# A change to a kernel

A Trainium2 kernel in raw Bass. Each change is traced through the code before it is run; then its result is given, and at the end why.

## The inputs

From the reference program:

~~~python
kernel_name = 'mk_seq_postln_d1_jaxref_r8_218c4b'
~~~

The reference program's inputs, by name, type and shape:

~~~text
L0_attn_x: float32 [16, 256, 128]
L0_attn_ln0_w: float32 [128]
L0_attn_ln0_b: float32 [128]
L0_attn_ln1_w: float32 [128]
L0_attn_ln1_b: float32 [128]
L0_attn_ln2_w: float32 [128]
L0_attn_ln2_b: float32 [128]
L0_attn_time_decay: float32 [128]
L0_attn_time_first: float32 [128]
L0_attn_tmk: float32 [128]
L0_attn_tmv: float32 [128]
L0_attn_tmr: float32 [128]
L0_attn_Wk: float32 [128, 128]
L0_attn_Wv: float32 [128, 128]
L0_attn_Wr: float32 [128, 128]
L0_attn_Wo: float32 [128, 128]
L0_attn_cmk: float32 [128]
L0_attn_cmr: float32 [128]
L0_attn_Wfk: float32 [512, 128]
L0_attn_Wfr: float32 [128, 128]
L0_attn_Wfv: float32 [128, 512]
L0_ffn_Ws1: float32 [128, 512]
L0_ffn_bs1: float32 [512]
L0_ffn_Ws2: float32 [256, 128]
L0_ffn_bs2: float32 [128]
L0_ffn_We1: float32 [12, 128, 768]
L0_ffn_be1: float32 [12, 768]
L0_ffn_We2: float32 [12, 384, 128]
L0_ffn_be2: float32 [12, 128]
L0_ffn_Wr: float32 [128, 12]
L0_ffn_br: float32 [12]
~~~

## The kernel

This version passes the check below. Parts that the changes do not touch are left out, as marked.

~~~python
import concourse.bass as bass
from concourse import mybir
from contextlib import ExitStack
def build(nc, x, out, vecs, rows, sqw, wfk, wfv, wrt, ws1, ws2, we1, we2, be1, be2, bs2):
    F32, BF16 = mybir.dt.float32, mybir.dt.bfloat16
    I32, U32 = mybir.dt.int32, mybir.dt.uint32
    ALU = mybir.AluOpType
    ACT = mybir.ActivationFunctionType
    AX = mybir.AxisListType
    ds = bass.ds
    B, T, C = x.shape
    P = 128
    N = B * T
    NT = N // P
    CT = 4
    CH = NT // CT
    W = CT * P
    SQ = W // T
    E = we1.shape[0]
    HR = we2.shape[1]
    HK = HR // P
    H1 = 2 * HR
    HF = wfk.shape[1] // P
    HS = ws2.shape[0] // P
    K = 2
    SLOTS = K * N
    TILES = (SLOTS + E * (P - 1)) // P
    U = 5
    XB, YO = 2 * U, 2 * U
# ... lines 30 to 33 left out
    UNUSED = TILES - SLOTS // P
    PADS = E + UNUSED
    EX = E + 1
# ... lines 37 to 42 stand in the diff
    unused_v = dispatch[E * REGION:, :].rearrange("(i p) c -> p i c", p=P)
    pad_rows = nc.dram_tensor("pad_rows", (E * P, RW), F32, kind="Internal").ap()
    pad_rows_v = pad_rows.rearrange("(i p) c -> p i c", p=P)
    routed = nc.dram_tensor("routed_rows", (SLOTS + PADS * P, C), F32, kind="Internal").ap()
    routed_v = routed[0:SLOTS, :].rearrange("(k n p t) c -> p k n t c", p=P, k=K, t=CT)
    ctx = ExitStack()
    with ctx:
        def sb(name, shape, dt=F32):
            return ctx.enter_context(nc.sbuf_tensor(name, shape, dt))
# ... lines 52 to 76 left out
        be1_sb = sb("be1_sb", [E, H1])
        ones_row = sb("ones_row", [1, E])
        of_expert = sb("of_expert", [EX, TILES])
        tile_bias = sb("tile_bias", [P, H1 // P, TILES])
# ... lines 81 to 87 left out
        ident = sb("ident", [P, P])
# ... lines 89 to 91 left out
        lane_f = sb("lane_f", [P, P])
# ... lines 93 to 97 left out
        base_tile = sb("base_tile", [P, E])
        run = sb("run", [P, E])
        ntl = sb("ntl", [P, EX])
        low_p = sb("low_p", [P, 1])
        word_c = sb("word_c", [P, 1])
        code_c = sb("code_c", [P, 1])
        code_b = sb("code_b", [EX, P])
        keep_first = sb("keep_first", [P, E])
        keep_i = sb("keep_i", [P, E], I32)
        ones_ex = sb("ones_ex", [P, EX])
# ... lines 108 to 122 left out
        wait_here = sb("wait_here", [1, 1])
        lg = sb("lg", [P, NT, E])
# ... lines 125 to 130 stand in the diff
        z0 = tmp("z0", [P, CT, C])
        z0w = tmp("z0w", [P, CT, C])
# ... lines 133 to 137 left out
        both = {n: tmp(f"both{n}", [P, CT, 2]) for n in "012"}
# ... lines 139 to 160 left out
        kf = tmp("kf", [P, HF, W])
        th2 = tmp("th2", [P, W])
        x2c = tmp("x2c", [P, W])
        s13 = tmp("s13", [P, CT, C])
        x3c = tmp("x3c", [P, CT, C])
# ... lines 166 to 193 stand in the diff
        goes = [sb(f"goes{b}", [P, U, 2]) for b in range(DB)]
# ... lines 195 to 210 left out
        banks = [ctx.enter_context(nc.psum_tensor(f"bank{i}", [P, 512], F32)) for i in range(8)]
        pk, pv, pr, pT, pf0, pf1, pkv, po = banks
        pf = (pf0, pf1)
        s = {}
        for n in ("w_loaded rows_loaded turned_sign mix_w_ready x_loaded consts pool_consts edges scaled "
                  "bn0 bn1 bn2 bn3 pow0 pow1 pow2 pow3 nmr0 nmr1 nmr2 nmr3 "
                  "z0_ready z0w_ready x0_ready z1_ready hT_psum hT_ready k_ready v_ready r_ready "
                  "pp_ready delta_ready gaps_ready exp_ready ev_ready states_ready rec_ready s13_ready y_half nd_ready den_half den_ready th_ready yT_ready "
# ... lines 219 to 229 stand in the diff
            s2[n] = sem("e_" + n)
# ... lines 231 to 233 left out
        y_loaded = [sem(f"y_loaded{m}") for m in range(CH)]
        stored = sem("stored")
        LAST_B = len(BATCH) - 1
# ... lines 237 to 243 stand in the diff
            return pkv if j and c >= EARLY else pv
        fin = [banks[c][:, :].rearrange("p (n c) -> p n c", c=C) for c in range(CH)]
# ... lines 246 to 248 left out
        def attention_sync(sp):
# ... lines 250 to 259 left out
            sp.wait_ge(s["pads_built"], 1)
            for to, lo, hi in ((pad_rows_v, 0, E), (unused_v, E, PADS)):
                sp.dma_start(to[:, :, 0:C], zero_row.unsqueeze(1).to_broadcast([P, hi - lo, C])).then_inc(s["pads_written"], 16)
                sp.dma_start(to[:, :, C:RW], pad_cols[:, lo:hi, :]).then_inc(s["pads_written"], 16)
# ... lines 264 to 277 left out
        def chosen(v, b):
            nv = nc.vector
            lo, hi = BATCH[b][0] * CT, BATCH[b][1] * CT
            m = hi - lo
            def routed_by(ins):
                routed_ops[0] += 1
                ins.then_inc(s["route"], 1)
                v.wait_ge(s["route"], routed_ops[0])
            v.wait_ge(s["logits_ready"], BATCH[b][1])
            for k, of in enumerate((lg[:, lo:hi, :], lg2[:, 0:m, :])):
                found = rows_all[:, lo:hi, CODE] if k == 0 else which[:, 0:m]
                routed_by(nv.tensor_reduce(top[k][:, 0:m], of, AX.X, ALU.max))
                routed_by(nv.tensor_tensor(eq[:, 0:m, :], of, over(top[k][:, 0:m], E), ALU.is_equal))
                routed_by(nv.tensor_tensor(eq[:, 0:m, :], eq[:, 0:m, :], under(keep_first[:, :], m), ALU.mult))
                routed_by(nv.tensor_reduce(found, eq[:, 0:m, :], AX.X, ALU.max))
                routed_by(nv.tensor_tensor(pick[k][:, 0:m, :], under(keep_first[:, :], m), over(found, E), ALU.is_equal))
                if k == 0:
                    routed_by(nv.scalar_tensor_tensor(lg2[:, 0:m, :], pick[0][:, 0:m, :], -1e30, of, ALU.mult, ALU.add))
            nv.tensor_tensor(fall[:, 0:m], top[1][:, 0:m], top[0][:, 0:m], ALU.subtract).then_inc(s["fall_ready"], 1)
            nv.tensor_tensor(sel[:, BT - m:BT, :], pick[0][:, 0:m, :], pick[1][:, 0:m, :], ALU.add).then_inc(s["chosen"], 1)
        def placed(v, b, ps):
            nv = nc.vector
            lo, hi = BATCH[b][0] * CT, BATCH[b][1] * CT
            m = hi - lo
            def routed_by(ins):
                routed_ops[0] += 1
                ins.then_inc(s["route"], 1)
                v.wait_ge(s["route"], routed_ops[0])
            v.wait_ge(s["rel_ready"], b + 1)
            routed_by(nv.tensor_scalar(total[:, 0:m], rel[:, 0:m], 1.0, None, ALU.add))
            routed_by(nv.reciprocal(rows_all[:, lo:hi, W0], total[:, 0:m]))
            routed_by(nv.tensor_tensor(w_second[:, 0:m], rel[:, 0:m], rows_all[:, lo:hi, W0], ALU.mult))
            nv.tensor_tensor(rows_all[:, lo:hi, DW], w_second[:, 0:m], rows_all[:, lo:hi, W0], ALU.subtract)
            v.wait_ge(s["prefix_ready"], b + 1)
            routed_by(nv.tensor_tensor(eq[:, 0:m, :], ps[:, 0:m * E].rearrange("p (n e) -> p n e", e=E), under(run[:, :], m), ALU.add))
            nv.tensor_tensor(run[:, :], run[:, :], ps[:, m * E:(m + 1) * E], ALU.add)
            for k in range(K):
                last = nv.tensor_tensor(pick[k][:, 0:m, :], pick[k][:, 0:m, :], eq[:, 0:m, :], ALU.mult)
            routed_by(last)
            for k in range(K):
                last = nv.tensor_reduce(slot[:, k, 0:m], pick[k][:, 0:m, :], AX.X, ALU.add)
            routed_by(last)
            nv.tensor_copy(slot_i[:, :, lo:hi], slot[:, :, 0:m]).then_inc(s["slots_ready"], 1)
        def fallen(a, b):
            m = (BATCH[b][1] - BATCH[b][0]) * CT
            a.wait_ge(s["fall_ready"], b + 1)
            nc.scalar.activation(rel[:, 0:m], fall[:, 0:m], ACT.Exp, scale=1.0 / TAU).then_inc(s["rel_ready"], 1)
        def prefixes(t, b, ps):
            nt = nc.tensor
            m = (BATCH[b][1] - BATCH[b][0]) * CT
            t.wait_ge(s["chosen"], b + 1)
# ... lines 329 to 334 left out
            last.then_inc(s["prefix_ready"], 1)
        def scatter_rows(g, first, last):
            ng = nc.gpsimd
            for i in range(first, last):
                n, k = i // K, i % K
                for b, (lo, hi) in enumerate(BATCH):
# ... lines 341 to 347 stand in the diff
            nv = nc.vector
# ... lines 349 to 387 left out
            def number_rows():
                v.wait_ge(s["iotas"], 1)
                nv.tensor_copy(pad_cols[:, :, TOKEN - C], pad_i[:, :]).then_inc(s["pads_built"], 1)
# ... lines 391 to 398 left out
                nv.tensor_scalar(code_c[:, :], part_f[:, :], -1.0, float(E), ALU.mult, ALU.add).then_inc(s["scaled"], 1)
                v.wait_ge(s["scaled"], 4)
                nv.scalar_tensor_tensor(word_c[:, :], part_f[:, :], 16.0 * (REGION // P), low_p[:, :], ALU.mult, ALU.add)
                nv.tensor_scalar(code_b[:, :], lane_f[0:EX, :], 0.0, code_c[0:EX, 0:1], ALU.mult, ALU.add).then_inc(s["scaled"], 1)
# ... lines 403 to 424 left out
            def stats3(c):
                after(v, "nmr3", c)
                v.wait_ge(s["x3_ready"], c + 1)
                stats("3", x3c, c)
# ... lines 429 to 437 left out
            def gaps(c):
# ... lines 439 to 442 left out
                nv.scalar_tensor_tensor(by_sequence(gap[:, 1, :]), by_sequence(pk[:, :]), col(FIRST), pp[:, :, 0:T],
                                        ALU.add, ALU.subtract).then_inc(s["delta_ready"], 1)
# ... lines 445 to 451 left out
            def states(c):
                after(v, "nd_ready", c)
                v.wait_ge(s["ev_ready"], c + 1)
                for q in range(SQ):
                    at = slice(q * T, (q + 1) * T)
# ... lines 457 to 460 left out
            def carried(c):
                after(v, "yT_ready", c)
                v.wait_ge(s["states_ready"], c + 1)
                for n in range(2):
                    last = nv.tensor_tensor(by_sequence(nd[:, n, :]), ab[:, n, :, 0:T], by_sequence(old_in_output), ALU.mult)
# ... lines 466 to 484 left out
            def x3(c):
                v.wait_ge(s["th2_ready"], c + 1)
                v.wait_ge(s["kv_ready"], c + 1)
                after(v, "x3_ready", c)
                nv.scalar_tensor_tensor(x2c[:, :], th2[:, :], 1.0, pkv[:, :], ALU.add, ALU.mult).then_inc(s["x2_step"], 1)
                v.wait_ge(s["x2_step"], c + 1)
                v.wait_ge(s["s13_ready"], c + 1)
                after(v, "xn_ready", c)
                nv.scalar_tensor_tensor(x3c[:, :, :].rearrange("p n c -> p (n c)"), x2c[:, :], 0.5,
                                        s13[:, :, :].rearrange("p n c -> p (n c)"),
                                        ALU.mult, ALU.add).then_inc(s["x3_ready"], 1)
            def logits(c):
                v.wait_ge(s["logits_psum"], c + 1)
                nv.tensor_tensor(lg[:, ds(c * CT, CT), :], pT[:, 0:CT * E].rearrange("p (n e) -> p n e", e=E),
                                 br_sb.unsqueeze(1).to_broadcast([P, CT, E]), ALU.add).then_inc(s["logits_ready"], 1)
            done = [0]
            def tiled_by(ins):
                done[0] += 1
                ins.then_inc(s2["tiles_step"], 1)
                v.wait_ge(s2["tiles_step"], done[0])
            def shared_act(c, j):
                v.wait_ge(s2["sh_up"], c * HS + j + 1)
                v.wait_ge(s2["sh_gelu"], c * HS + j + 1)
                if j == 0:
                    after2(v, "sh_out", c)
                nv.scalar_tensor_tensor(ash[:, j, :], up_bank(c, j)[:, :], col(BS1 + j), gsh[:, j, :], ALU.add,
                                        ALU.mult).then_inc(s2["sh_act"], 1)
            def shared_take(c):
                if c == 0:
                    v.wait_ge(s["bias_loaded"], 16)
# ... lines 515 to 555 stand in the diff
            one_over(1); output(1); stats1(4); weigh_v(2); states(2); stats2(1); maximum(3); carried(2); gaps(3)
            stats0(6); x3(0); stats3(0); mix(1); one_over(2); output(2); stats1(5); weigh_v(3); stats0(7)
            stats2(2); states(3); maximum(4); carried(3); gaps(4); x3(1); mix(2); stats3(1); one_over(3)
            logits(0); output(3); weigh_v(4); states(4); stats2(3); carried(4); maximum(5); stats1(6); gaps(5)
            one_over(4); x3(2); mix(3); stats3(2); logits(1); stats1(7); output(4); chosen(v, 0); weigh_v(5)
            stats2(4); states(5); logits(2); maximum(6); carried(5); gaps(6); x3(3); mix(4); stats3(3)
            placed(v, 0, pT[:, PT_PREFIX]); one_over(5); output(5); weigh_v(6); stats2(5)
            states(6); maximum(7); carried(6); gaps(7); x3(4); mix(5); stats3(4); one_over(6); output(6)
# ... lines 564 to 573 stand in the diff
            na = nc.scalar
            def decays():
                a.wait_ge(s["w_loaded"], 5 * 16)
                na.activation(dec[:, 5:6], col(DECAY), ACT.Exp).then_inc(s["consts"], 1)
# ... lines 578 to 620 left out
            def by_channel(c):
                a.wait_ge(s["xnT_psum"], c + 1)
                na.activation(xnT_all[:, ds(c * W, W)], pT[:, :], ACT.Copy).then_inc(s["xnT_ready"], 1)
            def below(c):
# ... lines 625 to 627 left out
                na.activation(below_m[:, :, :], gap[:, :, :], ACT.Relu).then_inc(s["gaps_ready"], 1)
            def factors(c):
# ... lines 630 to 632 left out
                na.activation(e_minus[:, :, :], below_m[:, :, :], ACT.Exp, scale=-1.0).then_inc(s["exp_ready"], 1)
            def x1(c):
# ... lines 635 to 637 left out
                na.activation(x1c[:, :, :], po[:, :].rearrange("p (n c) -> p n c", c=C), ACT.Copy).then_inc(s["x1_ready"], 1)
            def gate(c):
                a.wait_ge(s["r_ready"], c + 1)
                after(a, "y_half", c)
                na.activation(th[:, :], pr[:, :], ACT.Tanh, scale=0.5).then_inc(s["th_ready"], 1)
            def gate2(c):
                a.wait_ge(s["r2_ready"], c + 1)
                after(a, "x2_step", c)
                na.activation(th2[:, :], pr[:, :], ACT.Tanh, scale=0.5).then_inc(s["th2_ready"], 1)
            def relu(c, j):
                a.wait_ge(s["fk_ready"], c * HF + j + 1)
                if j == 0:
                    after(a, "kv_ready", c)
                na.activation(kf[:, j, :], pf[j % 2][:, :], ACT.Relu).then_inc(s["relu_done"], 1)
            def square(c, j):
                a.wait_ge(s["relu_done"], c * HF + j + 1)
                na.activation(kf[:, j, :], kf[:, j, :], ACT.Square).then_inc(s["sq_act"], 1)
            def shared_gelu(c, j):
# ... lines 656 to 665 stand in the diff
            relu(0, 1); gate(2); square(0, 0); relu(0, 2); x1(1); square(0, 2); relu(0, 3); square(0, 1)
            square(0, 3); norm1(4); norm2(1); below(3); affine2(1); affine2k(1); factors(3); gate2(1)
# ... lines 668 to 679 left out
            shared_gelu(0, 0); gate(7); norm3(5); shared_gelu(0, 1); relu(6, 0); relu(6, 1); by_channel(5)
            square(6, 0); relu(6, 2); square(6, 1); relu(6, 3); x1(7); square(6, 2); square(6, 3); norm2(7)
            gate2(6); affine2(7); affine2k(7); shared_gelu(1, 0); fallen(a, 2); relu(7, 0); square(7, 0)
            relu(7, 1); square(7, 1); relu(7, 2); square(7, 2); relu(7, 3); square(7, 3); norm3(6)
            shared_gelu(1, 1); gate2(7); by_channel(6); shared_gelu(2, 0); shared_gelu(2, 1)
# ... lines 685 to 691 stand in the diff
            ng.tensor_tensor(nm[:, :], mv_[:, :, 0], minus4[:, :], ALU.mult).then_inc(step, 1)
# ... lines 693 to 696 left out
        def attention_gpsimd(g):
            ng = nc.gpsimd
            ng.memset(ident[:, :], 0.0).then_inc(s["pool_consts"], 1)
# ... lines 700 to 711 left out
            def deviation(c, n):
                g.wait_ge(s["bn" + n], c * 2 + 2)
                after(g, ("z0_ready", "z1_ready", "z2_ready", "xn_ready")[int(n)], c)
                if n == "3":
                    over_deviation(g, veps[n], negm3, rstd[n], nmr3, mv[n], s["pow" + n], c, s["nmr" + n])
                else:
                    ng.tensor_tensor(veps[n][:, :], mv[n][:, :, 1], eps4[:, :], ALU.add).then_inc(s["pow" + n], 1)
                    g.wait_ge(s["pow" + n], c * 2 + 1)
                    ng.tensor_tensor(rstd[n][:, :], veps[n][:, :], half[:, :], ALU.pow).then_inc(s["pow" + n], 1)
                    g.wait_ge(s["pow" + n], c * 2 + 2)
                    ng.tensor_tensor(both[n][:, :, :], mv[n][:, :, 0:3:2], over(rstd[n][:, :], 2), ALU.mult).then_inc(s["nmr" + n], 1)
# ... lines 723 to 730 left out
            def shift0(c):
                g.wait_ge(s["z0w_ready"], c + 1)
                if c == CH - 1:
                    g.wait_ge(s["pads_written"], 4 * 16)
                ng.tensor_tensor(x0_all[:, ds(c * CT, CT), :], z0w[:, :, :],
                                 ln0b.unsqueeze(1).to_broadcast([P, CT, C]), ALU.add).then_inc(s["x0_ready"], 1)
# ... lines 737 to 748 left out
            deviation(4, "1"); deviation(1, "2"); shift0(5); add_new(2); deviation(0, "3"); residual(1)
            deviation(6, "0"); deviation(5, "1"); deviation(2, "2"); add_new(3); residual(2); deviation(1, "3")
            deviation(7, "0"); weigh0(6); shift0(6); deviation(3, "2"); add_new(4); weigh0(7); deviation(6, "1")
            shift0(7); deviation(2, "3"); deviation(7, "1"); residual(3); deviation(4, "2"); add_new(5)
            residual(4); deviation(3, "3"); scatter_rows(g, 0, 7); deviation(5, "2"); scatter_rows(g, 7, 9)
# ... lines 754 to 761 stand in the diff
            t.wait_ge(s["pool_consts"], 2)
            t.wait_ge(s["edges"], 1)
            def turned(of):
                for n in range(CT):
                    last = nt.transpose(pT[:, n * P:(n + 1) * P], of[:, n, :], ident[:, :])
                return last
            readers = {"pT": None, "pr": None}
# ... lines 769 to 775 stand in the diff
                    t.wait_ge(s["mix_w_ready"], 1)
                o = to[:, :].rearrange("p (q t) -> p q t", t=T)
                nt.matmul(o, mixa[:, n, :], hT[:, :, 1:T + 1], start=True, stop=False)
                nt.matmul(o, mixb[:, n, :], hT[:, :, 0:T], start=False, stop=True).then_inc(s[name], 1)
# ... lines 780 to 799 left out
            def turn3(c):
                t.wait_ge(s["xn_ready"], c + 1)
                take_bank("pT", "xnT_ready", c + 1)
                turned(x_all[:, c * CT:(c + 1) * CT, :]).then_inc(s["xnT_psum"], 1)
            def router(c):
                t.wait_ge(s["xnT_ready"], c + 1)
                take_bank("pT", "logits_ready", c + 1)
                for n in range(CT):
                    last = nt.matmul(pT[:, n * E:(n + 1) * E], xnT_all[:, c * W + n * P:c * W + (n + 1) * P], wrt_sb[:, :],
                                     start=True, stop=True)
                last.then_inc(s["logits_psum"], 1)
# ... lines 811 to 819 left out
            def receptance2(c):
                t.wait_ge(s["h2_ready"], c + 1)
                take_bank("pr", "th2_ready", c + 1)
                for n in range(CT):
                    q, at = n * P // T, n * P % T
# ... lines 825 to 827 left out
            def mixed_channels(c):
                t.wait_ge(s["sq_act"], (c + 1) * HF)
# ... lines 830 to 844 left out
            def bank_read(c, j, of, first, other):
# ... lines 846 to 851 left out
                else:
                    t.wait_ge(*(other if j else first))
            def shared_up(c, j):
                t.wait_ge(s["expert_w_loaded"], 5 * 16)
                bank_read(c, j, "sh_act", (s["delta_ready"], CH), (s["th2_ready"], CH))
                nt.matmul(up_bank(c, j)[:, :], ws1_sb[:, j * P:(j + 1) * P],
                          xnT_all[:, c * W:(c + 1) * W], start=True, stop=True).then_inc(s2["sh_up"], 1)
            def shared_gate(c, j):
                t.wait_ge(s["expert_w_loaded"], 5 * 16)
                bank_read(c, j, "sh_gelu", (s["ev_ready"], CH), (s["x2_step"], CH))
                nt.matmul(gate_bank(c, j)[:, :], ws1_sb[:, (HS + j) * P:(HS + j + 1) * P],
                          xnT_all[:, c * W:(c + 1) * W], start=True, stop=True).then_inc(s2["sh_gate"], 1)
            def shared_back(c):
                if c == 0:
                    t.wait_ge(s["x1_ready"], CH)
                t.wait_ge(s2["sh_act"], (c + 1) * HS)
                if c == 2:
                    t.wait_ge(s["relu_done"], CH * HF)
                after2(t, "sh_taken", max(c - 1, min(c, 1)))
# ... lines 871 to 888 stand in the diff
            rwkv(0); values(2); keys(2); turn2(0); receptance2(0); hidden(0, 0); turn1(3); receptance(2)
            hidden(0, 1); rwkv(1); hidden(0, 2); hidden(0, 3); keys(3); values(3); mixed_channels(0); turn2(1)
            receptance2(1); hidden(1, 0); hidden(1, 1); hidden(1, 2); receptance(3); turn3(0); rwkv(2); turn1(4)
            hidden(1, 3); keys(4); mixed_channels(1); turn2(2); values(4); receptance2(2); router(0)
            hidden(2, 0); receptance(4); hidden(2, 1); hidden(2, 2); hidden(2, 3); turn1(5); rwkv(3); turn3(1)
            keys(5); values(5); mixed_channels(2); turn2(3); receptance2(3); router(1); hidden(3, 0)
            receptance(5); hidden(3, 1); turn1(6); rwkv(4); hidden(3, 2); hidden(3, 3); turn3(2); keys(6)
            router(2); mixed_channels(3); turn2(4); values(6); prefix(0); hidden(4, 0); receptance2(4)
            hidden(4, 1); receptance(6); hidden(4, 2); turn3(3); rwkv(5); turn1(7); hidden(4, 3); keys(7)
            mixed_channels(4); turn2(5); values(7); router(3); hidden(5, 0); hidden(5, 1); shared_up(0, 0)
            hidden(5, 2); hidden(5, 3); rwkv(6); turn3(4); receptance2(5); router(4); mixed_channels(5)
            turn2(6); receptance(7); shared_gate(0, 0); prefix(1); hidden(6, 0); hidden(6, 1); shared_gate(0, 1)
# ... lines 901 to 919 stand in the diff
                return sp.value_load(word[0:1, n:n + 1])
            def owner_in(at):
                return sp.snap(at & 15).with_bounds(min_val=0, max_val=E - 1)
            def load_rows(n, at):
                row = sp.snap((at >> 4) * P).with_bounds(min_val=0, max_val=E * REGION + (UNUSED - 1) * P)
                if n >= XB:
                    sp.wait_ge(s2["goes_ready"], (n - XB) // U + 1)
# ... lines 927 to 931 left out
                sp.dma_start(w1[n % U][:, :], we1_sb[:, ds(e, 1), :].rearrange("p a h -> p (a h)")).then_inc(w1_loaded[n % U], 16)
# ... lines 933 to 950 stand in the diff
                at = slice(c * CT, (c + 1) * CT)
                sp.dma_start(y_first[:, at, :], routed_v[:, 0, c:c + 1, :, :].rearrange("p n t c -> p (n t) c")).then_inc(y_loaded[c], 16)
                sp.dma_start(y_second[:, at, :], routed_v[:, 1, c:c + 1, :, :].rearrange("p n t c -> p (n t) c")).then_inc(y_loaded[c], 16)
            for c in range(CH):
                sp.wait_ge(s2["fin_out"], c + 1)
                sp.dma_start(out_v[:, c * CT:(c + 1) * CT, :], fo[c][:, :, :]).then_inc(stored, 16)
            sp.wait_ge(stored, CH * 16)
# ... lines 958 to 963 stand in the diff
            for c in range(CH):
                g.wait_ge(s2["fin_ready"], c * 2 + 2)
                over_deviation(g, fve[c], fne[c], frs[c], fnm[c], fmv[c], s2["fin_pow"], c, s2["fin_nmr"])
        def experts_vector(v):
            nv = nc.vector
            def group_of(r):
                b, at, steps = r % DB, r * U % XB, r * 3
                return b, flat[:, at * RW:(at + U) * RW].rearrange("p (m c) -> p m c", c=RW), steps
            def where_to(r):
# ... lines 973 to 975 left out
                nv.tensor_tensor(other[b][:, :], rows[:, :, CODE], own_code[:, r * U:(r + 1) * U], ALU.not_equal).then_inc(s2["goes_step"], 1)
            def where_moved(r):
                b, rows, steps = group_of(r)
                v.wait_ge(s2["goes_step"], steps + 1)
                nv.tensor_tensor(moved[b][:, :, :], rows[:, :, SECOND:SECOND + 2], other[b][:, :].unsqueeze(2).to_broadcast([P, U, 2]),
                                 ALU.mult).then_inc(s2["goes_step"], 1)
            def where_goes(r):
                b, rows, steps = group_of(r)
                v.wait_ge(s2["goes_step"], steps + 2)
                nv.tensor_tensor(goes[b][:, :, :], moved[b][:, :, :], rows[:, :, TOKEN:TOKEN + 2], ALU.add).then_inc(s2["goes_step"], 1)
                v.wait_ge(s2["goes_step"], steps + 3)
                nv.tensor_copy(goes_to[b][:, :], goes[b][:, :, 0]).then_inc(s2["goes_ready"], 1)
            def act_of(n):
                for j in range(HK):
                    at = slice(j * P, (j + 1) * P)
# ... lines 991 to 995 left out
            def give_y(n):
                after2(v, scattered[n % YO], n // YO * 16)
                v.wait_ge(s2["goes_ready"], n // U + 1)
                v.wait_ge(s2["wb_ready"], n + 1)
# ... lines 1000 to 1006 stand in the diff
            for n in range(TILES):
# ... lines 1008 to 1028 left out
        def experts_scalar(a):
            na = nc.scalar
            a.wait_ge(s2["bias_ready"], 1)
            def take_x(n):
                a.wait_ge(s2["xT_psum"], n + 1)
                after2(a, "up_ready", (n - U + 1) * HK)
                na.activation(xT[n % U][:, :], ps_x[:, 0:P], ACT.Copy).then_inc(s2["xT_ready"], 1)
            def gelu_of(n):
                for j in range(HK):
                    a.wait_ge(s2["gate_ready"], n * HK + j + 1)
                    after2(a, "act_ready", (n - 2) * HK + j + 1)
                    na.activation(gl[n % 2][:, j * P:(j + 1) * P], ps_g[j][:, 0:P], ACT.Gelu,
                                  bias=tile_bias[:, HK + j, n:n + 1]).then_inc(s2["gelu_ready"], 1)
            def owner_of(packed_word, m):
                return a.snap((packed_word >> (BITS * (m + 1))) & (2 ** BITS - 1)).with_bounds(min_val=0, max_val=E - 1)
            def weigh_bias(n, e):
                a.wait_ge(s2["goes_ready"], n // U + 1)
                after2(a, "yo_ready", n - 1)
                na.activation(wb[n % 2][:, :], be2_all[:, ds(e * C, C)], ACT.Copy, scale=goes[n // U % DB][:, n % U, 1:2]).then_inc(s2["wb_ready"], 1)
            a.wait_ge(s2["owner_ready"], 1)
            take_x(0)
# ... lines 1050 to 1055 stand in the diff
                if n % U == 0:
                    packed_word = a.value_load(packed[0:1, ds(n // U, 1)])
                weigh_bias(n, owner_of(packed_word, n % U))
            for c in range(CH):
# ... lines 1060 to 1064 left out
        def experts_tensor(t):
            nt = nc.tensor
            def turn_x(n):
                t.wait_ge(x_loaded2[n % XB], (n // XB + 1) * 16)
                after2(t, "xT_ready", n)
                nt.transpose(ps_x[:, 0:P], xg[n % XB][:, 0:C], ident[:, :]).then_inc(s2["xT_psum"], 1)
            def experts_of(r):
                word = t.value_load(packed[0:1, ds(r, 1)])
# ... lines 1073 to 1085 left out
            def second(m, n, e):
                t.wait_ge(s2["act_ready"], n * HK + HK)
                after2(t, "yo_ready", n)
                for j in range(HK):
                    last = nt.matmul(ps_y[:, 0:C], actT[m][:, j * P:(j + 1) * P],
# ... lines 1091 to 1104 stand in the diff
                up_of(w, n)
                if n == 0:
                    t.wait_ge(s2["sh_taken"], CH)
                if n + 2 < TILES:
# ... lines 1109 to 1114 left out
            def add_turned(c):
                for n in range(CT):
                    at = slice(n * P, (n + 1) * P)
                    nt.matmul(banks[c][:, at], xnT_all[:, c * W + n * P:c * W + (n + 1) * P], ident[:, :], start=n == 0, stop=False)
            t.wait_ge(s2["gelu_ready"], TILES * HK)
            t.wait_ge(s2["act_ready"], TILES * HK)
            t.wait_ge(s2["xT_ready"], TILES)
            for c in range(CH - 1):
                add_turned(c)
            t.wait_ge(s2["yo_ready"], TILES)
# ... lines 1125 to 1180 left out
~~~

## The check

Each version is built for the chip and then run in the instruction-level simulator with its race detector on. The run must end, and the outputs must be finite and agree with the reference within bounds. A version can fail by a data race, a semaphore race, a deadlock, NaN or inf, wrong values, a read of memory that it has not written, or a refusal by the build. The simulator fills memory that was never written with NaN and refuses most reads of bytes that still belong to an earlier tile.

## Change 1, to the kernel above

~~~diff
--- before.py
+++ after.py
@@ -37,6 +37,10 @@
     EPS, NEG, TAU = 1e-5, -1e38, 1.5
     BATCH = ((0, 2), (2, 4), (4, 6), (6, 8))
     BT = 2 * CT
+    LATE = BATCH[-1][0] * CT * K
+    AHEAD = -(-(LATE * P - E * (P - 1)) // P) // U * U
+    LISTS = ((0, AHEAD), (AHEAD, TILES))
+    PRELOOP = LATE + CT * K
     x_v = x.rearrange("b t c -> (b t) c").rearrange("(n p) c -> p n c", p=P)
     out_v = out.rearrange("b t c -> (b t) c").rearrange("(n p) c -> p n c", p=P)
     dispatch = nc.dram_tensor("dispatched_rows", (E * REGION + UNUSED * P, RW), F32, kind="Internal").ap()
@@ -125,6 +129,29 @@
         below_p = sb("below_p", [P, 2, W])
         below_m = sb("below_m", [P, 2, W])
         gsh, ash = below_p, below_m
+        run_i = sb("run_i", [P, E], I32)
+        run_t = sb("run_t", [P, E], I32)
+        run_f = sb("run_f", [P, E])
+        pad_at = sb("pad_at", [1, E], I32)
+        edge_of = sb("edge_of", [P, 3, EX])
+        first, cumt, origin = edge_of[:, 0, :], edge_of[:, 1, :], edge_of[:, 2, :]
+        edge_on = sb("edge_on", [EX, 3, EX])
+        edge_at = sb("edge_at", [EX, 3])
+        capped = sb("capped", [P, 2, EX])
+        taken = sb("taken", [P, EX])
+        from_tile = sb("from_tile", [P, E])
+        word_at = sb("word_at", [EX, 2])
+        word = sb("word", [1, TILES], I32)
+        own_code = sb("own_code", [P, TILES])
+        owner = sb("owner", [1, TILES + U])
+        GROUPS = TILES // U
+        BITS = (E - 1).bit_length()
+        SPAN = U + 1
+        assert SPAN * BITS <= 24
+        places = sb("places", [1, SPAN])
+        owner_at = sb("owner_at", [1, GROUPS, SPAN])
+        packed_f = sb("packed_f", [1, GROUPS])
+        packed = sb("packed", [1, GROUPS], I32)
         block_buffers = ExitStack()
         def tmp(name, shape, dt=F32):
             return block_buffers.enter_context(nc.sbuf_tensor(name, shape, dt))
@@ -166,28 +193,6 @@
         block_buffers.close()
         be2_all = sb("be2_all", [P, E * C])
         after_hT = sb("after_hT", [P, SQ, T + 1])
-        run_i = sb("run_i", [P, E], I32)
-        run_t = sb("run_t", [P, E], I32)
-        run_f = sb("run_f", [P, E])
-        pad_at = sb("pad_at", [1, E], I32)
-        edge_of = sb("edge_of", [P, 2, EX])
-        first, cumt = edge_of[:, 0, :], edge_of[:, 1, :]
-        edge_on = sb("edge_on", [EX, 2, EX])
-        edge_at = sb("edge_at", [EX, 2])
-        tile_no = sb("tile_no", [EX, TILES])
-        beyond = sb("beyond", [EX, TILES])
-        word_at = sb("word_at", [EX, 1])
-        word = sb("word", [1, TILES], I32)
-        own_code = sb("own_code", [P, TILES])
-        owner = sb("owner", [1, TILES + U])
-        GROUPS = TILES // U
-        BITS = (E - 1).bit_length()
-        SPAN = U + 1
-        assert SPAN * BITS <= 24
-        places = sb("places", [1, SPAN])
-        owner_at = sb("owner_at", [1, GROUPS, SPAN])
-        packed_f = sb("packed_f", [1, GROUPS])
-        packed = sb("packed", [1, GROUPS], I32)
         DB = 4
         other = [sb(f"other{b}", [P, U]) for b in range(DB)]
         moved = [sb(f"moved{b}", [P, U, 2]) for b in range(DB)]
@@ -219,11 +224,11 @@
                   "po_ready x1_ready z2_ready h2_psum h2_ready h2k_ready mixed2 fk_ready relu_done split "
                   "sq_act r2_ready th2_ready kv_ready x2_step x3_ready xn_ready xnT_psum xnT_ready "
                   "logits_psum logits_ready rows_zero expert_w_loaded bias_loaded iotas "
-                  "pads_built pads_written route chosen fall_ready rel_ready prefix_ready slots_ready dispatched").split():
+                  "pads_built pads_written route chosen fall_ready rel_ready prefix_ready slots_ready dispatched dispatched_late").split():
             s[n] = sem(n)
         s2 = {}
         for n in ("bias_spread wb_ready rows_known pads_placed tiles_known tiles_step "
-                  "word_psum code_psum code_ready bias_psum bias_ready owner_ready own_ready goes_step goes_ready "
+                  "word_psum code_ready bias_psum bias_ready owner_ready own_ready goes_step goes_ready "
                   "sh_gate sh_up sh_gelu sh_act sh_out sh_taken "
                   "xT_psum xT_ready gate_ready up_ready gelu_ready act_ready y_ready yo_ready "
                   "fin_sum fin_ready fin_pow fin_nmr fin_out").split():
@@ -237,7 +242,7 @@
         ps_g, ps_a = banks[0:HK], [banks[3], banks[5], banks[6]]
         ps_y, ps_x = po, pf0
         EARLY = 2
-        sh_y, ps_tot, ps_code, ps_pre = (po, po) + (pf0, po) * (CH // 2 - 1), pT, pf1, pf1
+        sh_y, ps_tell = (po, po) + (pf0, po) * (CH // 2 - 1), pT
         def up_bank(c, j):
             return pr if j and c >= EARLY else pk
         def gate_bank(c, j):
@@ -341,7 +346,7 @@
                     if n == lo * CT and k == 0:
                         g.wait_ge(s["slots_ready"], b + 1)
                 ng.indirect_dma_start(dispatch, bass.IndirectOffsetOnAxis(ap=slot_i[:, k, n:n + 1], axis=0), rows_all[:, n, :],
-                                      None).then_inc(s["dispatched"], 16)
+                                      None).then_inc(s["dispatched_late" if i >= LATE else "dispatched"], 16)
         PT_PREFIX = slice(64, 64 + (BT + 1) * E)
         def attention_vector(v):
             nv = nc.vector
@@ -515,41 +520,53 @@
                 v.wait_ge(s2["sh_out"], c + 1)
                 at = slice(c * W, (c + 1) * W)
                 nv.scalar_tensor_tensor(xnT_all[:, at], sh_y[c][:, :], bs2_col[:, 0:1], xnT_all[:, at], ALU.add, ALU.add).then_inc(s2["sh_taken"], 1)
-            def find_tiles():
-                tiled_by(nv.tensor_copy(pad_at[:, :], run[0:1, :]))
-                v.wait_ge(s2["tiles_step"], done[0])
-                tiled_by(nv.tensor_scalar(run_i[:, :], run[:, :], float(P - 1), None, ALU.add))
-                nv.memset(wait_here[:, :], 0.0).then_inc(s2["rows_known"], 1)
+            def find_tiles(late):
+                lo, hi = LISTS[late]
+                if late:
+                    tiled_by(nv.tensor_copy(pad_at[:, :], run[0:1, :]))
+                    tiled_by(nv.tensor_scalar(run_i[:, :], run[:, :], float(P - 1), None, ALU.add))
+                    nv.memset(wait_here[:, :], 0.0).then_inc(s2["rows_known"], 1)
+                else:
+                    nv.memset(taken[:, :], 0.0)
+                    nv.tensor_copy(from_tile[:, :], base_tile[:, :])
+                    tiled_by(nv.tensor_copy(run_i[:, :], run[:, :]))
                 tiled_by(nv.tensor_scalar(run_t[:, :], run_i[:, :], P.bit_length() - 1, None, ALU.arith_shift_right))
                 tiled_by(nv.tensor_copy(run_f[:, :], run_t[:, :]))
-                tiled_by(nv.tensor_tensor(ntl[:, 0:E], run_f[:, :], base_tile[:, :], ALU.subtract))
-                tiled_by(nv.tensor_tensor_scan(cumt, ones_ex[:, :], ntl[:, :], 0.0, ALU.mult, ALU.add))
+                tiled_by(nv.tensor_tensor(ntl[:, 0:E], run_f[:, :], from_tile[:, :], ALU.subtract))
+                tiled_by(nv.tensor_tensor_scan(cumt, ones_ex[:, :], ntl[:, :], float(lo), ALU.mult, ALU.add))
                 tiled_by(nv.tensor_tensor(first, cumt, ntl[:, :], ALU.subtract))
-                nv.tensor_scalar(tile_no[:, :], lane_f[0:EX, 0:TILES], 1.0, None, ALU.add)
-                tiled_by(nv.tensor_tensor(edge_on[:, :, :], edge_of[0:EX, :, :], ident[0:EX, 0:EX].unsqueeze(1).to_broadcast([EX, 2, EX]), ALU.mult))
+                tiled_by(nv.tensor_tensor(origin, first, taken[:, :], ALU.subtract))
+                tiled_by(nv.tensor_tensor(edge_on[:, :, :], edge_of[0:EX, :, :], ident[0:EX, 0:EX].unsqueeze(1).to_broadcast([EX, 3, EX]), ALU.mult))
                 tiled_by(nv.tensor_reduce(edge_at[:, :], edge_on[:, :, :], AX.X, ALU.add))
-                nv.scalar_tensor_tensor(word_at[:, :], edge_at[:, 0:1], -16.0, word_c[0:EX, :], ALU.mult, ALU.add)
-                tiled_by(nv.tensor_scalar(beyond[:, :], tile_no[:, :], edge_at[:, 0:1], None, ALU.is_gt))
-                nv.scalar_tensor_tensor(of_expert[:, :], tile_no[:, :], edge_at[:, 1:2], beyond[:, :], ALU.is_le,
+                nv.scalar_tensor_tensor(word_at[:, late:late + 1], edge_at[:, 2:3], -16.0, word_c[0:EX, :], ALU.mult, ALU.add)
+                tiled_by(nv.tensor_scalar(of_expert[:, lo:hi], lane_f[0:EX, lo:hi], edge_at[:, 0:1], None, ALU.is_ge))
+                nv.scalar_tensor_tensor(of_expert[:, lo:hi], lane_f[0:EX, lo:hi], edge_at[:, 1:2], of_expert[:, lo:hi], ALU.is_lt,
                                         ALU.mult).then_inc(s2["code_ready"], 1)
-            def tell_tiles():
+            def leave_tiles():
+                tiled_by(nv.tensor_scalar(capped[:, :, :], edge_of[:, 0:2, :], float(AHEAD), None, ALU.min))
+                tiled_by(nv.tensor_tensor(taken[:, 0:E], capped[:, 1, 0:E], capped[:, 0, 0:E], ALU.subtract))
+                tiled_by(nv.tensor_tensor(from_tile[:, :], base_tile[:, :], taken[:, 0:E], ALU.add))
                 nv.memset(owner[:, :], 0.0)
                 for m in range(SPAN):
                     last = nv.memset(places[:, m:m + 1], float(2 ** (BITS * m)))
                 tiled_by(last)
-                v.wait_ge(s2["word_psum"], 1)
-                nv.scalar_tensor_tensor(word[:, :], lane_f[0:1, 0:TILES], 16.0, ps_tot[0:1, 0:TILES], ALU.mult,
+            def tell_tiles(late):
+                lo, hi = LISTS[late]
+                n, g0, g1 = hi - lo, lo // U, hi // U
+                v.wait_ge(s2["word_psum"], late + 1)
+                nv.scalar_tensor_tensor(word[:, lo:hi], lane_f[0:1, lo:hi], 16.0, ps_tell[0:1, 0:n], ALU.mult,
                                         ALU.add).then_inc(s2["tiles_known"], 1)
-                tiled_by(nv.tensor_copy(owner[:, 1:TILES + 1], ps_tot[0:1, P:P + TILES]))
-                for lo, hi, at in ((0, U, 0), (U, SPAN, U)):
-                    last = nv.tensor_tensor(owner_at[:, :, lo:hi], owner[:, at:at + TILES].rearrange("o (g m) -> o g m", m=U)[:, :, 0:hi - lo],
-                                            places[:, lo:hi].unsqueeze(1).to_broadcast([1, GROUPS, hi - lo]), ALU.mult)
+                tiled_by(nv.tensor_copy(owner[:, lo + 1:hi + 1], ps_tell[0:1, n:2 * n]))
+                for m0, m1, at in ((0, U, lo), (U, SPAN, lo + U)):
+                    last = nv.tensor_tensor(owner_at[:, g0:g1, m0:m1], owner[:, at:at + n].rearrange("o (g m) -> o g m", m=U)[:, :, 0:m1 - m0],
+                                            places[:, m0:m1].unsqueeze(1).to_broadcast([1, g1 - g0, m1 - m0]), ALU.mult)
                 tiled_by(last)
-                tiled_by(nv.tensor_reduce(packed_f[:, :], owner_at[:, :, :], AX.X, ALU.add))
-                nv.tensor_copy(packed[:, :], packed_f[:, :]).then_inc(s2["owner_ready"], 1)
-                v.wait_ge(s2["code_psum"], 1)
-                nv.tensor_copy(own_code[:, :], ps_code[:, 0:TILES]).then_inc(s2["own_ready"], 1)
-                v.wait_ge(s2["own_ready"], 1)
+                tiled_by(nv.tensor_reduce(packed_f[:, g0:g1], owner_at[:, g0:g1, :], AX.X, ALU.add))
+                nv.tensor_copy(packed[:, g0:g1], packed_f[:, g0:g1]).then_inc(s2["owner_ready"], 1)
+                v.wait_ge(s2["bias_psum"], late + 1)
+                nv.tensor_copy(own_code[:, lo:hi], ps_tell[:, 2 * n:3 * n]).then_inc(s2["own_ready"], 1)
+                nv.tensor_copy(tile_bias[:, :, lo:hi], ps_tell[:, 3 * n:9 * n].rearrange("p (j n) -> p j n", n=n)).then_inc(s2["bias_ready"], 1)
+                v.wait_ge(s2["own_ready"], late + 1)
             stats0(0); turn_rows(); stats0(1); stats1(0); prepare(); stats0(2); stats0(3); stats1(1); maximum(0); gaps(0)
             number_rows(); stats0(4); stats1(2); weigh_v(0); states(0); carried(0); maximum(1); gaps(1); one_over(0); output(0)
             stats1(3); stats0(5); weigh_v(1); stats2(0); states(1); carried(1); maximum(2); gaps(2); mix(0)
@@ -564,10 +581,10 @@
             logits(3); chosen(v, 1); stats2(6); weigh_v(7); logits(4); states(7); carried(7); x3(5); stats3(5)
             mix(6); placed(v, 1, pT[:, PT_PREFIX]); one_over(7); output(7); shared_act(0, 0); logits(5)
             stats2(7); chosen(v, 2); shared_act(0, 1); x3(6); mix(7); stats3(6)
-            shared_act(1, 0); placed(v, 2, pT[:, PT_PREFIX]); x3(7); shared_act(1, 1); stats3(7)
-            shared_take(0); logits(6); shared_act(2, 0); shared_act(2, 1); logits(7); chosen(v, 3)
+            shared_act(1, 0); placed(v, 2, pT[:, PT_PREFIX]); find_tiles(0); leave_tiles(); x3(7); shared_act(1, 1); stats3(7)
+            shared_take(0); logits(6); tell_tiles(0); shared_act(2, 0); shared_act(2, 1); logits(7); chosen(v, 3)
             shared_take(1); shared_act(3, 0); shared_act(3, 1); placed(v, 3, pT[:, PT_PREFIX])
-            find_tiles(); shared_act(4, 0); shared_act(4, 1); shared_take(2); tell_tiles(); shared_take(3); shared_act(5, 0)
+            find_tiles(1); shared_act(4, 0); shared_act(4, 1); shared_take(2); tell_tiles(1); shared_take(3); shared_act(5, 0)
             shared_act(5, 1); shared_take(4); shared_act(6, 0); shared_act(6, 1); shared_take(5)
             shared_act(7, 0); shared_act(7, 1); shared_take(6); shared_take(7)
         def attention_scalar(a):
@@ -656,10 +673,6 @@
                 a.wait_ge(s2["sh_gate"], c * HS + j + 1)
                 after2(a, "sh_act", c * HS - HS + j + 1)
                 na.activation(gsh[:, j, :], gate_bank(c, j)[:, :], ACT.Gelu, bias=col(BS1 + HS + j)).then_inc(s2["sh_gelu"], 1)
-            def take_biases():
-                a.wait_ge(s2["bias_psum"], 1)
-                na.activation(tile_bias[:, :, :].rearrange("p j n -> p (j n)"), ps_pre[:, 0:H1 // P * TILES],
-                              ACT.Copy).then_inc(s2["bias_ready"], 1)
             norm0(0); decays(); norm0(1); norm1(0); affine1(0); norm0(2); norm1(1); below(0); factors(0); gate(0)
             affine1(1); norm0(3); norm1(2); below(1); factors(1); norm0(4); affine1(2); gate(1); x1(0); norm1(3)
             norm2(0); affine2(0); affine2k(0); below(2); gate2(0); norm0(5); relu(0, 0); factors(2); affine1(3)
@@ -685,7 +698,7 @@
             norm3(7); by_channel(7); shared_gelu(3, 0); shared_gelu(3, 1); fallen(a, 3)
             shared_gelu(4, 0); shared_gelu(4, 1); shared_gelu(5, 0)
             shared_gelu(5, 1); shared_gelu(6, 0); shared_gelu(6, 1)
-            shared_gelu(7, 0); shared_gelu(7, 1); take_biases()
+            shared_gelu(7, 0); shared_gelu(7, 1)
         def over_deviation(g, ve, nm, rs, nmr_, mv_, step, c, ready):
             ng = nc.gpsimd
             ng.tensor_tensor(ve[:, :], mv_[:, :, 1], eps4[:, :], ALU.add)
@@ -754,8 +767,8 @@
             add_new(6); scatter_rows(g, 9, 11); deviation(4, "3"); scatter_rows(g, 11, 13); residual(5)
             scatter_rows(g, 13, 15); deviation(6, "2"); scatter_rows(g, 15, 16); add_new(7); deviation(5, "3")
             residual(6); scatter_rows(g, 16, 23); deviation(7, "2"); scatter_rows(g, 23, 28); residual(7)
-            scatter_rows(g, 28, 29); deviation(6, "3"); scatter_rows(g, 29, 36); deviation(7, "3")
-            scatter_rows(g, 36, 64)
+            scatter_rows(g, 28, 29); deviation(6, "3"); scatter_rows(g, 29, 38); deviation(7, "3")
+            scatter_rows(g, 38, PRELOOP)
         def attention_tensor(t):
             nt = nc.tensor
             t.wait_ge(s["w_loaded"], 5 * 16)
@@ -769,7 +782,7 @@
             def take_bank(bank, reader, count):
                 if readers[bank]:
                     for name in readers[bank][0].split():
-                        t.wait_ge(s[name], readers[bank][1])
+                        t.wait_ge(s[name] if name in s else s2[name], readers[bank][1])
                 readers[bank] = (reader, count)
             def mixed(c, n, to, name):
                 if c == 0 and n == 0:
@@ -871,18 +884,16 @@
                 for j in range(HS):
                     last = nt.matmul(sh_y[c][:, :], ws2_sb[:, j, :], ash[:, j, :], start=j == 0, stop=j == HS - 1)
                 last.then_inc(s2["sh_out"], 1)
-            def tell_words():
-                t.wait_ge(s2["code_ready"], 1)
-                take_bank("pT", "slots_ready", LAST_B + 1)
-                nt.matmul(ps_tot[0:1, 0:TILES], word_at[:, 0:1], of_expert[:, :], start=True, stop=True)
-                nt.matmul(ps_tot[0:1, P:P + TILES], low_p[0:EX, 0:1], of_expert[:, :], start=True, stop=True).then_inc(s2["word_psum"], 1)
-                t.wait_ge(s["relu_done"], CH * HF)
-                nt.matmul(ps_code[:, 0:TILES], code_b[:, :], of_expert[:, :], start=True, stop=True).then_inc(s2["code_psum"], 1)
-            def tell_biases():
-                t.wait_ge(s2["code_ready"], 1)
-                t.wait_ge(s2["own_ready"], 1)
+            def tell(late):
+                lo, hi = LISTS[late]
+                n = hi - lo
+                t.wait_ge(s2["code_ready"], late + 1)
+                take_bank("pT", "bias_ready", late + 1)
+                nt.matmul(ps_tell[0:1, 0:n], word_at[:, late:late + 1], of_expert[:, lo:hi], start=True, stop=True)
+                nt.matmul(ps_tell[0:1, n:2 * n], low_p[0:EX, 0:1], of_expert[:, lo:hi], start=True, stop=True).then_inc(s2["word_psum"], 1)
+                nt.matmul(ps_tell[:, 2 * n:3 * n], code_b[:, :], of_expert[:, lo:hi], start=True, stop=True)
                 for j in range(H1 // P):
-                    last = nt.matmul(ps_pre[:, j * TILES:(j + 1) * TILES], be1_sb[:, j * P:(j + 1) * P], of_expert[0:E, :],
+                    last = nt.matmul(ps_tell[:, (3 + j) * n:(4 + j) * n], be1_sb[:, j * P:(j + 1) * P], of_expert[0:E, lo:hi],
                                      start=True, stop=True)
                 last.then_inc(s2["bias_psum"], 1)
             turn1(0); keys(0); values(0); receptance(0); turn1(1); keys(1); turn1(2); receptance(1); values(1)
@@ -901,19 +912,20 @@
             turn3(5); hidden(6, 2); hidden(6, 3); router(5); rwkv(7); shared_gate(1, 0); shared_up(0, 1)
             receptance2(6); mixed_channels(6); turn2(7); shared_back(0); prefix(2); hidden(7, 0); hidden(7, 1)
             shared_up(1, 0); hidden(7, 2); hidden(7, 3); shared_gate(1, 1); receptance2(7); mixed_channels(7)
-            shared_up(1, 1); turn3(6); shared_gate(2, 0); router(6); shared_gate(2, 1); shared_up(2, 0)
+            shared_up(1, 1); turn3(6); shared_gate(2, 0); router(6); tell(0); shared_gate(2, 1); shared_up(2, 0)
             shared_gate(3, 0); shared_back(1); turn3(7); shared_up(2, 1); router(7); shared_up(3, 0)
             shared_gate(3, 1); shared_back(2); shared_up(3, 1); prefix(3); shared_gate(4, 0); shared_back(3)
-            shared_up(4, 0); shared_gate(4, 1); shared_up(4, 1); tell_words(); shared_gate(5, 0); shared_back(4)
+            shared_up(4, 0); shared_gate(4, 1); shared_up(4, 1); tell(1); shared_gate(5, 0); shared_back(4)
             shared_gate(5, 1); shared_up(5, 0); shared_up(5, 1); shared_gate(6, 0); shared_gate(6, 1)
             shared_back(5); shared_up(6, 0); shared_gate(7, 0); shared_up(6, 1); shared_gate(7, 1)
-            shared_up(7, 0); shared_back(6); shared_up(7, 1); tell_biases(); shared_back(7)
+            shared_up(7, 0); shared_back(6); shared_up(7, 1); shared_back(7)
         def experts_sync(sp):
             sp.wait_ge(s["hT_psum"], CH)
             sp.wait_ge(s["x0_ready"], CH)
             sp.dma_start(be2_all[:, :], be2.rearrange("e c -> (e c)").partition_broadcast(P)).then_inc(s2["bias_spread"], 16)
-            sp.wait_ge(s2["rows_known"], 1)
-            for n in range(E):
+            def place_pad(n):
+                if n == 0:
+                    sp.wait_ge(s2["rows_known"], 1)
                 to = sp.value_load(pad_at[0:1, n:n + 1], min_val=0, max_val=E * REGION - P)
                 sp.dma_start(dispatch[ds(to, P), :], pad_rows[n * P:(n + 1) * P, :]).then_inc(s2["pads_placed"], 16)
             def word_of(n):
@@ -933,18 +945,23 @@
             sp.wait_ge(s2["tiles_known"], 1)
             for n in range(U):
                 load_weights(n, owner_in(word_of(n)))
-            sp.wait_ge(s["dispatched"], SLOTS // P * 16)
-            sp.wait_ge(s2["pads_placed"], E * 16)
+            sp.wait_ge(s["dispatched"], LATE * 16)
             for n in range(U):
                 load_rows(n, word_of(n))
             owners = {}
             for n in range(U, TILES + U):
                 if n >= 2 * U:
                     load_weights(n - U, owners.pop(n - U))
+                if n == AHEAD:
+                    sp.wait_ge(s2["tiles_known"], 2)
+                    sp.wait_ge(s["dispatched_late"], (SLOTS // P - LATE) * 16)
+                    sp.wait_ge(s2["pads_placed"], E * 16)
                 if n < TILES:
                     at = word_of(n)
                     owners[n] = owner_in(at)
                     load_rows(n, at)
+                if n >= 2 * U and n % 2 == 0 and (n - 2 * U) // 2 < E:
+                    place_pad((n - 2 * U) // 2)
             for m in range(YO):
                 sp.wait_ge(scattered[m], len(range(m, TILES, YO)) * 16)
             for c in range(CH):
@@ -958,6 +975,8 @@
         def experts_gpsimd(g):
             ng = nc.gpsimd
             for n in range(TILES):
+                if n % 2 == 0 and PRELOOP + n // 2 < SLOTS // P:
+                    scatter_rows(g, PRELOOP + n // 2, PRELOOP + n // 2 + 1)
                 g.wait_ge(s2["yo_ready"], n + 1)
                 ng.indirect_dma_start(routed, bass.IndirectOffsetOnAxis(ap=goes_to[n // U % DB][:, n % U:n % U + 1], axis=0), yo[n % YO][:, :],
                                       None).then_inc(scattered[n % YO], 16)
@@ -1000,7 +1019,7 @@
                 v.wait_ge(s2["y_ready"], n + 1)
                 nv.scalar_tensor_tensor(yo[n % YO][:, :], ps_y[:, 0:C], goes[n // U % DB][:, n % U, 1:2], wb[n % 2][:, :],
                                         ALU.mult, ALU.add).then_inc(s2["yo_ready"], 1)
-            v.wait_ge(s2["bias_ready"], 1)
+            v.wait_ge(s2["bias_ready"], 2)
             where_to(0)
             where_moved(0)
             where_goes(0)
@@ -1050,6 +1069,9 @@
             take_x(1)
             a.wait_ge(s2["bias_spread"], 16)
             for n in range(TILES):
+                if n == AHEAD:
+                    a.wait_ge(s2["bias_ready"], 2)
+                    a.wait_ge(s2["owner_ready"], 2)
                 gelu_of(n)
                 if n + 2 < TILES:
                     take_x(n + 2)
@@ -1091,14 +1113,15 @@
                               we2_sb[:, ds(e, 1), j, :].rearrange("p a c -> p (a c)"), start=j == 0, stop=j == HK - 1)
                 last.then_inc(s2["y_ready"], 1)
             t.wait_ge(s2["owner_ready"], 1)
-            t.wait_ge(s2["own_ready"], 1)
-            t.wait_ge(s2["bias_ready"], 1)
+            t.wait_ge(s2["bias_ready"], 2)
             t.wait_ge(s2["sh_taken"], CH - 1)
             turn_x(0)
             turn_x(1)
             t.wait_ge(s2["sh_gelu"], CH * HS)
             for n in range(TILES):
                 r, w = n // U, n % U
+                if n == AHEAD:
+                    t.wait_ge(s2["owner_ready"], 2)
                 if w == 0:
                     e = experts_of(r)
                 gate_of(w, n, r)
~~~

### Trace

1. Hunks in order.
- Constants: LATE, AHEAD, LISTS, PRELOOP.
- Tile-list buffers move above `block_buffers`; new: `capped`, `taken`, `from_tile`, `origin`; `word_at` becomes [EX, 2].
- Old allocations removed, with `tile_no`, `beyond`.
- Semaphores: `dispatched_late` added, `code_psum` removed.
- `ps_tell = pT` replaces `ps_tot`, `ps_code`, `ps_pre`.
- `scatter_rows` splits its increment at LATE.
- `find_tiles(late)`, `leave_tiles`, `tell_tiles(late)`; VectorE now writes `tile_bias`.
- Vector schedule: early list after `placed(v, 2)`.
- `take_biases` removed.
- GpSimd scatter ranges.
- `take_bank` accepts `s2` names.
- `tell(late)` writes nine column groups of pT.
- Tensor schedule: `tell(0)` after `router(6)`, `tell(1)` after `shared_up(4, 1)`.
- `experts_sync`: `place_pad` inside the loop, waits at `n == AHEAD`.
- `experts_gpsimd`: late scatters.
- Waits on `bias_ready` 2 and `owner_ready` 2.

2. Numbers. BATCH ends at 8, so CH = 8, NT = 32, SLOTS = 8192, SLOTS // P = 64, matching the old `scatter_rows(g, 36, 64)`. The old `ps_pre[:, 0:H1 // P * TILES]` with six groups fits 512 columns only for TILES ≤ 85. The grouping by U needs TILES divisible by 5. E = 16 gives (8192 + 2032) // 128 = 79 and E = 8 gives 71; E = 12 gives 9716 // 128 = 75, consistent with `at & 15`. With E = 12: LATE = 6·4·2 = 48; AHEAD = ceil((6144 − 1524)/128) = 37, rounded down to 35; LISTS = (0, 35), (35, 75); PRELOOP = 56. pT needs 9·40 = 360 columns, inside one bank.

3. Scatter counts. Scatters 0..47 give `dispatched` = 768 = `LATE * 16`. Scatters 48..55 run before the loop, 56..63 at n = 0, 2, …, 14 of `experts_gpsimd`: 16 increments, `(64 − 48) * 16` = 256. Each wait asks for the full total, so no partial count meets it. Scatter 63 sits behind `yo_ready` ≥ 14, which needs only tiles below 35. Sync waits for it at n = 35, so no cycle.

4. `place_pad` runs at n = 10, 12, …, 32 for pads 0..11, all before the wait `pads_placed` ≥ E·16 at n = 35. Do pads overwrite rows that early `load_rows` read? `pad_at` is the final `run`; pads start at or after the last real row, and early tiles are whole tiles below `run >> 7` after batch 2. Late scatters go to slots at or beyond that `run`. The ranges are disjoint. `pad_at` is read behind `rows_known` ≥ 1.

5. List arithmetic. After three batches 6144 rows exist, so whole tiles number at least 37 ≥ 35; every early tile has an owner. Early: `from_tile = base_tile`, `taken = 0`, `origin = first`. `memset(taken)` and the copy to `from_tile` carry no increment, but the following `tiled_by` copy waits on a later instruction of the same in-order queue, ahead of their readers. `leave_tiles` caps at 35, so Σ`taken` = 35. Late: the scan starts at 35 and `origin = first − taken`, so tile t maps to t − first + taken inside its expert. Column E has `taken` 0. The old test tile+1 > first and tile+1 ≤ cumt equals t ≥ first and t < cumt. The mapping is preserved.

6. The packed word of group 6 includes `owner[35]`, tile 34, written early at `lo + 1:hi + 1`; group 7 starts from the same element. `memset(owner)` now runs once, in `leave_tiles`, before both writes.

7. Bank handover on pT. `router(6)` registers (`logits_ready`, 7); `tell(0)` waits for it and for `code_ready` 1, which `find_tiles(0)` gives before `logits(6)`. `turn3(7)` then waits `bias_ready` ≥ 1, given in `tell_tiles(0)` right after `logits(6)`. On TensorE `shared_back(1)` precedes `turn3(7)` and needs `sh_act` 4 and `sh_taken` 1, both earlier on VectorE. `tell(1)` waits on the reader that `prefix(3)` registered; that line is left out. No deadlock shows.

8. Inside `tell`. `word_psum` fires on the second matmul (columns n:2n). After it TensorE issues, with no wait, `nt.matmul(ps_tell[:, 2 * n:3 * n], code_b…)` and six bias matmuls into `ps_tell[:, (3 + j) * n:(4 + j) * n]`. All seven write bank pT on 128 partitions, quadrant 0 included.

9. Inside `tell_tiles`. VectorE waits `word_psum` ≥ late + 1 and at once reads `ps_tell[0:1, 0:n]`, then `ps_tell[0:1, n:2 * n]`: bank pT, quadrant 0. The wait on `bias_psum` comes only afterwards, before the `own_code` copy. Is anything earlier on VectorE ordering these reads after the seven matmuls? For late = 0, `logits(6)` waits on `router(6)`, which precedes `tell(0)`. For late = 1, `shared_take(2)` waits `sh_out` 3, from `shared_back(2)`, earlier than `tell(1)`. Neither implies `bias_psum`. In the other direction TensorE waits for neither `tiles_known` nor `tiles_step` before matmul three. The reads of columns 0..69 and the writes of columns 70..314 are unordered.

10. Do disjoint columns save it? The Trainium skill, page "PSUM — Partial Sum Buffer", states that two engines on one bank and quadrant at once collide even at different addresses, and that guards must go by bank and quadrant. Before the change the matmuls after `word_psum` went to pf1 (`ps_code`, `ps_pre`), so pT was quiet during these reads. Now VectorE reaches `tell_tiles(0)` directly from `logits(6)`, whose increment releases `tell(0)`, so it is already waiting when `word_psum` fires: the overlap is a real bank conflict.

11. Removed waits. `tell_words` waited `relu_done` for pf1, which `tell` no longer touches. `experts_tensor` drops `own_ready`; `bias_ready` 2 is incremented after the `own_code` copy on the same queue and covers the last pT read. `start=True` clears bits only; each group is a single matmul, so earlier columns keep their data.

12. New readers with a first wait at 1. Sync reads `word[0:35]` after `tiles_known` 1 and the rest after 2. ScalarE reads `tile_bias[..., n]` and `packed` below 35 after count 1, from 35 after count 2. Counts come from one engine in order, so each value has one meaning. In the late pass VectorE rewrites `edge_at` and other columns of `of_expert` and `word_at`, after `tell_tiles(0)` has waited on `bias_psum` 1. `xg` loads may now start earlier; what `xg` aliases lies in lines left out.

13. Space: the moved buffers add about 2 KiB per partition beside the block buffers; the total cannot be formed. VectorE reading PSUM with one PSUM input per instruction is legal.

14. Weighing. Counts, values and ordering of the DMAs close. The fault is steps 8–10: VectorE reads pT after `word_psum` while TensorE still writes seven matmuls into the same bank and quadrant, unordered on every schedule, first at `tell(0)`. The forecast is a data race reported as a PSUM bank conflict.

Verdict before the run: it fails with a data race (chance of passing: 14 in 100).

### Result

The version failed with a data race.

~~~text
PsumBankConflict: PSUM bank conflict (core 0): DVE READ(bank3) and the earlier PE WRITE(bank3) both use PSUM bank 3, partitions 0-31, and nothing orders them: the earlier instruction is PE instruction #503 and engine DVE is only synchronized with PE instructions through #496.
Prior Instruction I-8884 :  PE Matmult out=[dt.float32@bank3_set+280:[[512, 128], [1, 35]]] in=[dt.float32@of_expert_set:[[75, 12], [1, 35]], dt.float32@be1_sb_set+640:[[768, 12], [1, 128]]] start_tensor_calc=True stop_tensor_calc=True tile_size=(32, 128) tile_position=(0, 0)  update:S[e_bias_psum]++1
Current Instruction I-3901 : DVE TensorScalarPtr wait:S[e_word_psum]>=1 out=[dt.int32@word_set:[[75, 1], [1, 35]]] in=[dt.float32@lane_f_set:[[128, 1], [1, 35]], 16, dt.float32@bank3_set:[[512, 1], [1, 35]]] op0=AluOpType.mult reverse0=False op1=AluOpType.add reverse1=False apply_transpose=False is_tensor_scalar_addr=False is_scalar_tensor_tensor=True is_tensor_tensor_scan=False negate_second_output=False  update:S[e_tiles_known]++1
~~~

## Trying a fix

Steps 8 to 10 found this: PE instruction #503 is the last bias matmul of `tell(0)`, updating `e_bias_psum`; DVE's `word` read waits only for `e_word_psum`, so it is ordered only through PE #496, seven instructions earlier. The read needs `bias_psum`, which covers every matmul into pT.

~~~diff
--- before.py
+++ after.py
@@ -229,5 +229,5 @@
         s2 = {}
         for n in ("bias_spread wb_ready rows_known pads_placed tiles_known tiles_step "
-                  "word_psum code_ready bias_psum bias_ready owner_ready own_ready goes_step goes_ready "
+                  "code_ready bias_psum bias_ready owner_ready own_ready goes_step goes_ready "
                   "sh_gate sh_up sh_gelu sh_act sh_out sh_taken "
                   "xT_psum xT_ready gate_ready up_ready gelu_ready act_ready y_ready yo_ready "
@@ -554,5 +554,5 @@
                 lo, hi = LISTS[late]
                 n, g0, g1 = hi - lo, lo // U, hi // U
-                v.wait_ge(s2["word_psum"], late + 1)
+                v.wait_ge(s2["bias_psum"], late + 1)
                 nv.scalar_tensor_tensor(word[:, lo:hi], lane_f[0:1, lo:hi], 16.0, ps_tell[0:1, 0:n], ALU.mult,
                                         ALU.add).then_inc(s2["tiles_known"], 1)
@@ -564,5 +564,4 @@
                 tiled_by(nv.tensor_reduce(packed_f[:, g0:g1], owner_at[:, g0:g1, :], AX.X, ALU.add))
                 nv.tensor_copy(packed[:, g0:g1], packed_f[:, g0:g1]).then_inc(s2["owner_ready"], 1)
-                v.wait_ge(s2["bias_psum"], late + 1)
                 nv.tensor_copy(own_code[:, lo:hi], ps_tell[:, 2 * n:3 * n]).then_inc(s2["own_ready"], 1)
                 nv.tensor_copy(tile_bias[:, :, lo:hi], ps_tell[:, 3 * n:9 * n].rearrange("p (j n) -> p j n", n=n)).then_inc(s2["bias_ready"], 1)
@@ -891,5 +890,5 @@
                 take_bank("pT", "bias_ready", late + 1)
                 nt.matmul(ps_tell[0:1, 0:n], word_at[:, late:late + 1], of_expert[:, lo:hi], start=True, stop=True)
-                nt.matmul(ps_tell[0:1, n:2 * n], low_p[0:EX, 0:1], of_expert[:, lo:hi], start=True, stop=True).then_inc(s2["word_psum"], 1)
+                nt.matmul(ps_tell[0:1, n:2 * n], low_p[0:EX, 0:1], of_expert[:, lo:hi], start=True, stop=True)
                 nt.matmul(ps_tell[:, 2 * n:3 * n], code_b[:, :], of_expert[:, lo:hi], start=True, stop=True)
                 for j in range(H1 // P):
~~~

Each pass increments `bias_psum` once, on its last matmul, so all four reads of pT in `tell_tiles` now follow all nine matmuls of `tell`, in both passes. TensorE waits for nothing from VectorE between those matmuls, so the later wait closes no cycle. No count or space grows. The remaining risk is a hidden fault: `tiles_known` 1 no longer follows `logits(7)`, so early loads may reach buffers still in use, whose layout is left out. Chance of passing: 66 in 100.

The patched version passed the check.

The run confirms that waiting for `bias_psum` before the first read orders both passes, and the check found no second fault; the feared reach into buffers still in use, a guess at left-out lines, did not show. The patch cures the fault; the part of `tell_tiles` that stood before the old `bias_psum` wait no longer overlaps the seven later matmuls. It was not run on a chip.

## Why change 1 failed

The deciding rule is in the Trainium skill, page "PSUM — Partial Sum Buffer": guards go by bank and quadrant, so a reader must be ordered against every write there, not only the one that made its columns. Here nothing holds the later matmuls back until the reads are done, so the reads must wait for the last of them. Before the change, pf1 took the later matmuls.

One increment on the last suffices because matmuls finish in program order (page "TensorE: Matmul & The Clock Gate"). On a chip an overlap in time would raise an error and mostly give wrong reads.

The trace in hindsight. Steps 8 to 10 decided it, and they hold.

Step 2 inferred E = 12 from divisibility by U, which other values also meet; the message confirms 12, TILES = 75 and n = 35. Step 7 rested on left-out lines (`after2`, the reader that `prefix(3)` registers), step 12 left the aliasing of `xg` open, and step 13 formed no space total. The patched version alters none of these, so its pass settles them for the check, not for the chip.

To carry over. When a change packs outputs from several PSUM banks into one, check that each read is ordered against every matmul into that bank and quadrant, not only the one that wrote its own columns: either the read waits for a matmul, or that matmul waits for the read.
